# A change to a kernel

A Trainium2 kernel in raw Bass. Each change is traced through the code before it is run; then its result is given, and at the end why.

## The inputs

The reference program's inputs, by name, type and shape:

~~~text
r_dense_features: float32 [2048, 128]
ids: int32 [2048, 26]
tbl_0: float32 [1250, 128]
tbl_1: float32 [1250, 128]
tbl_2: float32 [12500, 128]
tbl_3: float32 [12500, 128]
tbl_4: float32 [12500, 128]
tbl_5: float32 [12500, 128]
tbl_6: float32 [1250, 128]
tbl_7: float32 [1250, 128]
tbl_8: float32 [1000, 128]
tbl_9: float32 [1000, 128]
tbl_10: float32 [1000, 128]
tbl_11: float32 [125000, 128]
tbl_12: float32 [1250, 128]
tbl_13: float32 [1000, 128]
tbl_14: float32 [1250, 128]
tbl_15: float32 [1250, 128]
tbl_16: float32 [12500, 128]
tbl_17: float32 [12500, 128]
tbl_18: float32 [1250, 128]
tbl_19: float32 [1000, 128]
tbl_20: float32 [12500, 128]
tbl_21: float32 [1000, 128]
tbl_22: float32 [12500, 128]
tbl_23: float32 [1250, 128]
tbl_24: float32 [1250, 128]
tbl_25: float32 [1250, 128]
W_top1: float32 [607, 512]
b_top1: float32 [512]
W_top2: float32 [512, 256]
b_top2: float32 [256]
W_top3: float32 [256, 1]
~~~

## The kernel

This version passes the check below.

~~~python
import numpy as np
import concourse.bass as bass
from concourse import mybir
from contextlib import ExitStack
F32 = mybir.dt.float32
F32R = mybir.dt.float32r
I32 = mybir.dt.int32
ACT = mybir.ActivationFunctionType
ALU = mybir.AluOpType
BATCH, DIM, TABLES = 2048, 128, 26
FEATURES = TABLES + 1
HID1, HID2 = 512, 256
PAIRS = FEATURES * (FEATURES - 1) // 2
P = 128
TILE, CHUNK_TILES = P, 2
TILES = BATCH // TILE
CHUNK = TILE * CHUNK_TILES
CHUNKS = BATCH // CHUNK
MEMBERS = 4
GROUPS = TILE // MEMBERS
CHUNK_GROUPS = GROUPS * CHUNK_TILES
GROUP_COLS = MEMBERS * FEATURES
BATCH_GROUPS = 4
GRAM_BATCHES = GROUPS // BATCH_GROUPS
TURNS = [([8, 9], 8), ([10, 13], 8), ([19, 21], 8), ([0, 1], 10)]
PICKED = [f for of_turn, _ in TURNS for f in of_turn]
PARTS_OF = {f: parts for of_turn, parts in TURNS for f in of_turn}
GATHERED = [f for f in range(TABLES) if f not in PICKED]
NT = len(TURNS)
PICK_ITEMS = [(turn, part) for turn, (_, parts) in enumerate(TURNS) for part in range(parts)]
PICKS = len(PICK_ITEMS)
PICK_END = [sum(parts for _, parts in TURNS[:turn + 1]) for turn in range(NT)]
PART_KINDS = sorted(set(PARTS_OF.values()))
PART_AT = {f: sum(PARTS_OF[g] for g in PICKED[:n]) for n, f in enumerate(PICKED)}
ALL_PARTS = sum(PARTS_OF[f] for f in PICKED)
RING = 3
UNIT_SIZES = [4, 4, 4, 3, 3]
NU = len(UNIT_SIZES)
UNIT_END = [sum(UNIT_SIZES[:u + 1]) for u in range(NU)]
UNITS = [GATHERED[UNIT_END[u] - UNIT_SIZES[u]:UNIT_END[u]] for u in range(NU)]
ROW_SLOTS = 5
PLACE = {f: 1 + n for n, f in enumerate(GATHERED + PICKED)}
EMB_SLOTS = 3
SHIFTS = (FEATURES - 1) // 2
PAIR_TILES = 3
PAIR_F = FEATURES // PAIR_TILES
PAIR_ROWS = SHIFTS * PAIR_F
WRAP_F = FEATURES - SHIFTS
H1_TILES, H2_TILES = HID1 // P, HID2 // P
ACCS = H1_TILES + H2_TILES + 1
LAST_K = [PAIR_TILES] * H1_TILES + [H1_TILES - 1] * H2_TILES + [H2_TILES - 1]
MLP_ITEMS = [(acc, k) for acc in range(ACCS) for k in range(LAST_K[acc] + 1)]
SPANS = [(c * CHUNK, CHUNK) for c in range(CHUNKS - 1)] + [((TILES - 2 + j) * TILE, TILE) for j in range(2)]
LAST_Q = len(SPANS) - 2
SCRATCH_DMAS = 2 * MEMBERS
ODD_PICKS, SECOND_PICKS = 5, 20
def merge(*lists):
    keyed = [((n + 0.5) / len(x), i, v) for i, x in enumerate(lists) for n, v in enumerate(x)]
    return [v for _, _, v in sorted(keyed, key=lambda k: k[:2])]
def turn_tables(turn):
    n0 = PICKED.index(TURNS[turn][0][0])
    return range(n0, n0 + len(TURNS[turn][0]))
def columns(event):
    kind, which = event[0], event[1:]
    if kind == "gram":
        return 4 * BATCH_GROUPS * GROUP_COLS
    if kind == "pick":
        return 2 * len(TURNS[PICK_ITEMS[which[1]][0]][0]) * CHUNK
    q, (acc, k) = which
    return (3 if acc < H1_TILES and k > 0 else 4) * SPANS[q][1]
def filler(t):
    gram = [("gram", t - 1, b) for b in range(GRAM_BATCHES)]
    if t % 2:
        c = (t + 1) // 2
        first = ODD_PICKS if t > 1 else SECOND_PICKS
        picks = [("pick", c, n) for n in range(first)] if c < CHUNKS else []
        mlp = [("mlp", (t - 3) // 2, m) for m in MLP_ITEMS] if t > 1 else []
        if t == TILES - 1:
            return gram + mlp + [("mlp", LAST_Q, m) for m in MLP_ITEMS]
        return picks[:2] + gram + merge(mlp, picks[2:])
    c = t // 2
    first = ODD_PICKS if t > 2 else SECOND_PICKS
    return gram + [("pick", c, n) for n in range(first, PICKS)]
def schedule():
    out = []
    for u in range(NU):
        if u < NT:
            out += [("table", n) for n in turn_tables(u)]
        out.append(("unit", 0, u))
        if u < NT:
            out += [("pick", 0, n) for n in range(PICK_END[u - 1] if u else 0, PICK_END[u])]
    for t in range(1, TILES):
        items = filler(t)
        total = sum(columns(x) for x in items)
        done, u = 0, 0
        for x in items:
            out.append(x)
            done += columns(x)
            while u < NU - 1 and done * UNIT_END[-1] >= total * UNIT_END[u]:
                out.append(("unit", t, u))
                u += 1
        out += [("unit", t, v) for v in range(u, NU)]
    out += [("gram", TILES - 1, b) for b in range(GRAM_BATCHES)]
    out += [("mlp", LAST_Q + 1, m) for m in MLP_ITEMS]
    return out
def build(nc, gathered_ids, picked_ids, x_t, x_p, tables, w_pairs, w_dense_a, w_dense_b, b1, w2, b2, w3, eye, row_of, out):
    ids_t = gathered_ids.rearrange("(t p) f -> p t f", p=P)
    picked_ids_c = picked_ids.rearrange("n (c m) -> c n m", m=CHUNK)
    events = schedule()
    scratch = nc.dram_tensor("gram_scratch", [2, FEATURES + SHIFTS, FEATURES, MEMBERS, CHUNK_GROUPS], F32).ap()
    last_scratch = nc.dram_tensor("last_scratch", [2, FEATURES + SHIFTS, FEATURES, MEMBERS, GROUPS], F32).ap()
    with ExitStack() as ctx:
        def sb(name, shape, dt=F32):
            return ctx.enter_context(nc.sbuf_tensor(name, shape, dt))
        def pb(name):
            return ctx.enter_context(nc.psum_tensor(name, [P, 512], F32))
        def sem(name):
            return ctx.enter_context(nc.semaphore(name))
        index = sb("index", [P, TILES, len(GATHERED)], I32)
        rows = sb("rows", [P, ROW_SLOTS, 4, DIM])
        x_tile = sb("x_tile", [P, 2, TILE])
        emb = sb("emb", [P, EMB_SLOTS, GROUPS, FEATURES, MEMBERS])
        halves = sb("halves", [P, 2, ALL_PARTS * DIM], F32R)
        row_sb = sb("row_sb", [P, len(PART_KINDS), max(PART_KINDS)])
        ids_sb = sb("ids_sb", [P, 2, len(PICKED), CHUNK], I32)
        one_hot = sb("one_hot", [P, RING, 2 * CHUNK], F32R)
        gram = sb("gram", [P, MEMBERS, FEATURES, CHUNK_GROUPS])
        raw_pairs = sb("raw_pairs", [PAIR_ROWS, PAIR_TILES, CHUNK])
        pairs = sb("pairs", [PAIR_ROWS, 2, PAIR_TILES, CHUNK], F32R)
        wp = sb("wp", [PAIR_ROWS, 2, PAIR_TILES, HID1], F32R)
        x_mlp = sb("x_mlp", [P, CHUNK])
        wx_sb = sb("wx_sb", [P, HID1])
        w2_sb = sb("w2_sb", [P, H1_TILES, HID2])
        w3_sb = sb("w3_sb", [P, H2_TILES])
        b1_sb = sb("b1_sb", [P, H1_TILES])
        b2_sb = sb("b2_sb", [P, H2_TILES])
        eye_sb = sb("eye_sb", [P, P])
        hidden = sb("hidden", [P, H1_TILES + H2_TILES, CHUNK])
        h1, h2 = hidden[:, 0:H1_TILES], hidden[:, H1_TILES:]
        y_row = h1[0:1, 0, :]
        gram_flat = gram[:].rearrange("r s g q -> r (s g q)")
        tile_cols = MEMBERS * FEATURES * GROUPS
        last_gram = [gram_flat[:, j * tile_cols:(j + 1) * tile_cols].rearrange(
            "r (s g q) -> r s g q", s=MEMBERS, g=FEATURES) for j in range(2)]
        spare = emb[:, EMB_SLOTS - 1].rearrange("d q f s -> d (q f s)")
        raw_tables = []
        for f in PICKED:
            home, first = (spare, TURNS[NT - 1][0][0]) if f in TURNS[NT - 1][0] else (gram_flat, PICKED[0])
            at = (PART_AT[f] - PART_AT[first]) * DIM
            raw_tables.append(home[:, at:at + PARTS_OF[f] * DIM])
        raw_wp = hidden[0:PAIR_ROWS].rearrange("r m n -> r (m n)").rearrange("r (k n) -> r k n", k=PAIR_TILES)
        wxb_at = PART_AT[TURNS[NT - 1][0][0]] * DIM
        wxb_sb = gram_flat[:, wxb_at:wxb_at + HID1]
        unit_ps = [pb(f"unit_ps{i}") for i in range(2)]
        gram_ps = [pb(f"gram_ps{i}") for i in range(2)]
        mlp_ps = [pb(f"mlp_ps{i}") for i in range(2)]
        turn_ps = [pb(f"turn_ps{i}") for i in range(2)]
        index_in = [sem(f"index_in{i}") for i in range(2)]
        ids_in = [[sem(f"ids_in{i}_{k}") for k in range(NT)] for i in range(2)]
        table_in = [sem(f"table_in{n}") for n in range(len(PICKED))]
        high_split, low_split = sem("high_split"), sem("low_split")
        row_in, eye_in, wp_in, weights_in = sem("row_in"), sem("eye_in"), sem("wp_in"), sem("weights_in")
        wp_high, wp_split, dense_summed = sem("wp_high"), sem("wp_split"), sem("dense_summed")
        x_in, x_placed = [sem(f"x_in{i}") for i in range(2)], sem("x_placed")
        gathered = [sem(f"gathered{i}") for i in range(ROW_SLOTS)]
        unit_ready, unit_taken = sem("unit_ready"), sem("unit_taken")
        one_hot_ready, one_hot_used, turn_taken = sem("one_hot_ready"), sem("one_hot_used"), sem("turn_taken")
        gram_ready, gram_taken, scratch_out = sem("gram_ready"), sem("gram_taken"), sem("scratch_out")
        x_mlp_in, pairs_in = sem("x_mlp_in"), [sem(f"pairs_in{k}") for k in range(PAIR_TILES)]
        pairs_high, pairs_split = sem("pairs_high"), sem("pairs_split")
        mlp_ready, mlp_taken, y_out = sem("mlp_ready"), sem("mlp_taken"), sem("y_out")
        WEIGHT_DMAS = 6
        def table_half(half, n):
            at = PART_AT[PICKED[n]] * DIM
            return halves[:, half, at:at + PARTS_OF[PICKED[n]] * DIM]
        def emb_place(t, place, n):
            return emb[:, t % EMB_SLOTS, :, place:place + n, :].rearrange("d q f s -> d f q s")
        def landed(n):
            return 16 * sum(UNIT_SIZES[m % NU] for m in range(n % ROW_SLOTS, n + 1, ROW_SLOTS))
        block = ctx.enter_context(nc.Block())
        @block.sync
        def _(sp):
            def load_ids(c, turn):
                if c >= 2 and turn == 0:
                    sp.wait_ge(one_hot_ready, PICKS * (c - 1))
                n0, n1 = turn_tables(turn)[0], turn_tables(turn)[-1] + 1
                sp.dma_start(ids_sb[:, c % 2, n0:n1, :], picked_ids_c[c][n0:n1].unsqueeze(0).broadcast_to(
                    [P, n1 - n0, CHUNK])).then_inc(ids_in[c % 2][turn], 16)
            def load_table(n):
                f = PICKED[n]
                sp.dma_start(raw_tables[n], tables[f].rearrange("(p r) d -> p (r d)", r=PARTS_OF[f])
                             ).then_inc(table_in[n], 16)
            def load_x(t):
                if t >= 2:
                    sp.wait_ge(x_placed, t - 1)
                sp.dma_start(x_tile[:, t % 2, :], x_t[:, t * TILE:(t + 1) * TILE]).then_inc(x_in[t % 2], 16)
            def write_gram(own, to):
                for s in range(MEMBERS):
                    sp.dma_start(to[0:FEATURES, :, s], own[s:GROUP_COLS:MEMBERS, s]).then_inc(scratch_out, 16)
                    sp.dma_start(to[FEATURES:FEATURES + SHIFTS, WRAP_F:, s],
                                 own[s:MEMBERS * SHIFTS:MEMBERS, s, WRAP_F:]).then_inc(scratch_out, 16)
            def read_pairs(of, groups, col):
                n = MEMBERS * groups
                row = FEATURES * n
                for k in range(PAIR_TILES):
                    first = of[1 + PAIR_F * k, PAIR_F * k, 0, :]
                    src = bass.AP(tensor=first.tensor, offset=first.offset,
                                  ap=[[row, SHIFTS], [row + n, PAIR_F], [1, n]])
                    sp.dma_start(raw_pairs[:, k, col:col + n], src
                                 ).then_inc(pairs_in[k], 16)
            def bounce(c):
                sp.wait_ge(gram_taken, GRAM_BATCHES * CHUNK_TILES * (c + 1))
                write_gram(gram, scratch[c % 2])
                if c:
                    sp.wait_ge(mlp_ready, ACCS * (c - 1) + H1_TILES)
                sp.dma_start(x_mlp[:, :], x_p[:, c * CHUNK:(c + 1) * CHUNK]).then_inc(x_mlp_in, 16)
                sp.wait_ge(scratch_out, 16 * SCRATCH_DMAS * (c + 1))
                read_pairs(scratch[c % 2], CHUNK_GROUPS, 0)
            def bounce_tile(j):
                sp.wait_ge(gram_taken, GRAM_BATCHES * (TILES - 1 + j))
                write_gram(last_gram[j], last_scratch[j])
                if j == 0:
                    sp.wait_ge(mlp_ready, ACCS * (LAST_Q - 1) + H1_TILES)
                    sp.dma_start(x_mlp[:, :], x_p[:, (CHUNKS - 1) * CHUNK:]).then_inc(x_mlp_in, 16)
                sp.wait_ge(scratch_out, 16 * SCRATCH_DMAS * (CHUNKS + j))
                if j == 1:
                    for k in range(PAIR_TILES):
                        sp.wait_ge(pairs_in[k], 16 * CHUNKS)
                read_pairs(last_scratch[j], GROUPS, j * TILE)
            def store(q):
                at, n = SPANS[q]
                sp.wait_ge(mlp_taken, ACCS * (q + 1))
                sp.dma_start(out[0:1, at:at + n], y_row[:, 0:n]).then_inc(y_out, 16)
            sp.dma_start(index[:, 0, :], ids_t[:, 0, :]).then_inc(index_in[0], 16)
            for turn in range(NT):
                for n in turn_tables(turn):
                    load_table(n)
                load_ids(0, turn)
                if turn == 0:
                    sp.dma_start(index[:, 1:, :], ids_t[:, 1:, :]).then_inc(index_in[1], 16)
            for t in range(2):
                load_x(t)
            sp.dma_start(raw_wp, w_pairs).then_inc(wp_in, 16)
            for turn in range(NT):
                load_ids(1, turn)
            for dst, src in ((wx_sb[:], w_dense_a), (wxb_sb, w_dense_b), (w2_sb[:], w2), (w3_sb[:], w3),
                             (b1_sb[:], b1), (b2_sb[:], b2)):
                sp.dma_start(dst, src).then_inc(weights_in, 16)
            for t in range(1, TILES):
                if t + 1 < TILES:
                    load_x(t + 1)
                if t % 2:
                    if (t + 3) // 2 < CHUNKS:
                        for turn in range(NT):
                            load_ids((t + 3) // 2, turn)
                    if t == TILES - 1:
                        bounce_tile(0)
                        store(LAST_Q - 1)
                else:
                    bounce(t // 2 - 1)
                    if t >= 4:
                        store(t // 2 - 2)
            store(LAST_Q)
            bounce_tile(1)
            store(LAST_Q + 1)
            sp.wait_ge(y_out, 16 * len(SPANS))
        @block.gpsimd
        def _(pool):
            for t in range(TILES):
                if t < 2:
                    pool.wait_ge(index_in[t], 16)
                for u, unit in enumerate(UNITS):
                    n = NU * t + u
                    if n >= ROW_SLOTS:
                        pool.wait_ge(unit_ready, n - ROW_SLOTS + 1)
                    for a, f in enumerate(unit):
                        nc.gpsimd.indirect_dma_start(
                            out=rows[:, n % ROW_SLOTS, a, :], out_offset=None, in_=tables[f],
                            in_offset=bass.IndirectOffsetOnAxis(ap=index[:, t, PLACE[f] - 1:PLACE[f]], axis=0),
                        ).then_inc(gathered[n % ROW_SLOTS], 16)
        @block.tensor
        def _(pe):
            def unit(t, u):
                n = NU * t + u
                pe.wait_ge(gathered[n % ROW_SLOTS], landed(n))
                if n >= 2:
                    pe.wait_ge(unit_taken, n - 1)
                for a in range(UNIT_SIZES[u]):
                    last = nc.tensor.transpose(unit_ps[n % 2][:, a * TILE:(a + 1) * TILE],
                                               rows[:, n % ROW_SLOTS, a, :], eye_sb[:, :])
                last.then_inc(unit_ready, 1)
            def gram_batch(t, b):
                if b == 0:
                    pe.wait_ge(unit_taken, NU * (t + 1))
                    pe.wait_ge(x_placed, t + 1)
                    pe.wait_ge(turn_taken, NT * (t // CHUNK_TILES + 1))
                n = GRAM_BATCHES * t + b
                if n >= 2:
                    pe.wait_ge(gram_taken, n - 1)
                for a in range(BATCH_GROUPS):
                    q = b * BATCH_GROUPS + a
                    group = emb[:, t % EMB_SLOTS, q].rearrange("d f s -> d (f s)")
                    last = nc.tensor.matmul(gram_ps[n % 2][0:GROUP_COLS, a * GROUP_COLS:(a + 1) * GROUP_COLS],
                                            group, group, start=True, stop=True)
                last.then_inc(gram_ready, 1)
            def pick(c, n):
                turn, part = PICK_ITEMS[n]
                of_turn, parts = TURNS[turn]
                if part == 0:
                    if c == 0:
                        pe.wait_ge(low_split, turn_tables(turn)[-1] + 1)
                    if NT * c + turn >= 2:
                        pe.wait_ge(turn_taken, NT * c + turn - 1)
                pe.wait_ge(one_hot_ready, PICKS * c + n + 1)
                for a, f in enumerate(of_turn):
                    at = (PART_AT[f] + part) * DIM
                    for half in range(2):
                        last = nc.tensor.matmul(
                            turn_ps[(NT * c + turn) % 2][:, a * CHUNK:(a + 1) * CHUNK], halves[:, half, at:at + DIM],
                            one_hot[:, (PICKS * c + n) % RING, a * CHUNK:(a + 1) * CHUNK],
                            start=(part == 0 and a == 0 and half == 0),
                            stop=(part == parts - 1 and a == len(of_turn) - 1 and half == 1),
                            skip_group_check=True)
                last.then_inc(one_hot_used, 1)
            def products(q, acc, k):
                at, n = SPANS[q]
                col = TILE if q == LAST_Q + 1 else 0
                if acc < H1_TILES:
                    m = slice(acc * P, (acc + 1) * P)
                    if k == 0:
                        return [(wx_sb[:, m], x_mlp[:, col:col + n])]
                    high, low = pairs[:, 0, k - 1, col:col + n], pairs[:, 1, k - 1, col:col + n]
                    return [(wp[:, 0, k - 1, m], high), (wp[:, 0, k - 1, m], low), (wp[:, 1, k - 1, m], high)]
                if acc < H1_TILES + H2_TILES:
                    m = acc - H1_TILES
                    return [(w2_sb[:, k, m * P:(m + 1) * P], h1[:, k, 0:n])]
                return [(w3_sb[:, k:k + 1], h2[:, k, 0:n])]
            def mlp_item(q, acc, k):
                done = ACCS * q
                if acc == 0 and k == 0:
                    pe.wait_ge(x_mlp_in, 16 * (min(q, LAST_Q) + 1))
                    if q == 0:
                        pe.wait_ge(weights_in, 16 * WEIGHT_DMAS)
                        pe.wait_ge(dense_summed, 1)
                        pe.wait_ge(wp_split, 1)
                if acc == 0 and k > 0:
                    pe.wait_ge(pairs_split, PAIR_TILES * q + k)
                if k == 0 and done + acc >= 2:
                    pe.wait_ge(mlp_taken, done + (acc if acc in (H1_TILES, ACCS - 1) else acc - 1))
                n = SPANS[q][1]
                o = mlp_ps[(done + acc) % 2][0:(1 if acc == ACCS - 1 else P), 0:n]
                pieces = products(q, acc, k)
                for i, (lhs, rhs) in enumerate(pieces):
                    last = nc.tensor.matmul(o, lhs, rhs, start=(k == 0 and i == 0),
                                            stop=(k == LAST_K[acc] and i == len(pieces) - 1))
                if k == LAST_K[acc]:
                    last.then_inc(mlp_ready, 1)
            pe.wait_ge(eye_in, 16)
            for kind, *which in events:
                if kind == "unit":
                    unit(*which)
                elif kind == "gram":
                    gram_batch(*which)
                elif kind == "pick":
                    pick(*which)
                elif kind == "mlp":
                    mlp_item(which[0], *which[1])
        @block.scalar
        def _(act):
            def take_unit(t, u):
                n, size = NU * t + u, UNIT_SIZES[u]
                if u == 0:
                    if t == EMB_SLOTS - 1:
                        act.wait_ge(low_split, len(PICKED))
                    if t >= EMB_SLOTS:
                        act.wait_ge(gram_ready, GRAM_BATCHES * (t - EMB_SLOTS + 1))
                act.wait_ge(unit_ready, n + 1)
                nc.scalar.copy(emb_place(t, PLACE[UNITS[u][0]], size),
                               unit_ps[n % 2][:, 0:size * TILE].rearrange("d (f q s) -> d f q s", f=size, s=MEMBERS)
                               ).then_inc(unit_taken, 1)
                if u == NU - 1:
                    act.wait_ge(x_in[t % 2], 16 * (t // 2 + 1))
                    nc.scalar.copy(emb_place(t, 0, 1)[:, 0],
                                   x_tile[:, t % 2, :].rearrange("d (q s) -> d q s", s=MEMBERS)).then_inc(x_placed, 1)
            def take_batch(t, b):
                n = GRAM_BATCHES * t + b
                act.wait_ge(gram_ready, n + 1)
                last = t >= TILES - CHUNK_TILES
                if b == 0 and t % CHUNK_TILES == 0 and t:
                    act.wait_ge(scratch_out, 16 * SCRATCH_DMAS * (t // CHUNK_TILES))
                if n == 0:
                    act.wait_ge(low_split, turn_tables(NT - 1)[0])
                    act.wait_ge(dense_summed, 1)
                to = last_gram[t % CHUNK_TILES] if last else gram
                q0 = b * BATCH_GROUPS + (0 if last else t % CHUNK_TILES * GROUPS)
                nc.scalar.copy(to[0:GROUP_COLS, :, :, q0:q0 + BATCH_GROUPS],
                               gram_ps[n % 2][0:GROUP_COLS, 0:BATCH_GROUPS * GROUP_COLS].rearrange(
                                   "r (q g s) -> r s g q", q=BATCH_GROUPS, s=MEMBERS)).then_inc(gram_taken, 1)
            def take_turn(c, turn):
                size, place = len(TURNS[turn][0]), PLACE[TURNS[turn][0][0]]
                act.wait_ge(one_hot_used, PICKS * c + PICK_END[turn])
                if c == 1 and turn == 0:
                    act.wait_ge(low_split, len(PICKED))
                if c and turn == 0:
                    act.wait_ge(gram_ready, GRAM_BATCHES * (CHUNK_TILES * c + 2 - EMB_SLOTS))
                src = turn_ps[(NT * c + turn) % 2][:, 0:size * CHUNK].rearrange(
                    "d (f j q s) -> d f j q s", f=size, j=CHUNK_TILES, s=MEMBERS)
                for j in range(CHUNK_TILES):
                    last = nc.scalar.copy(emb_place(CHUNK_TILES * c + j, place, size), src[:, :, j])
                last.then_inc(turn_taken, 1)
            def take_acc(q, acc):
                act.wait_ge(mlp_ready, ACCS * q + acc + 1)
                n = SPANS[q][1]
                src = mlp_ps[(ACCS * q + acc) % 2]
                if acc == 0 and q:
                    act.wait_ge(y_out, 16 * q)
                if acc == 0 and q == 0:
                    act.wait_ge(wp_split, 1)
                if acc < H1_TILES:
                    nc.scalar.activation(h1[:, acc, 0:n], src[:, 0:n], ACT.Relu,
                                         bias=b1_sb[:, acc:acc + 1]).then_inc(mlp_taken, 1)
                elif acc < ACCS - 1:
                    m = acc - H1_TILES
                    nc.scalar.activation(h2[:, m, 0:n], src[:, 0:n], ACT.Relu,
                                         bias=b2_sb[:, m:m + 1]).then_inc(mlp_taken, 1)
                else:
                    nc.scalar.copy(y_row[:, 0:n], src[0:1, 0:n]).then_inc(mlp_taken, 1)
            act.dma_start(row_sb[:], row_of).then_inc(row_in, 16)
            act.dma_start(eye_sb[:, :], eye).then_inc(eye_in, 16)
            def cast_table(n):
                act.wait_ge(table_in[n], 16)
                nc.scalar.copy(table_half(0, n), raw_tables[n]).then_inc(high_split, 1)
            for kind, *which in events:
                if kind == "table":
                    cast_table(*which)
                elif kind == "unit":
                    take_unit(*which)
                elif kind == "gram":
                    take_batch(*which)
                elif kind == "pick" and which[1] + 1 in PICK_END:
                    take_turn(which[0], PICK_END.index(which[1] + 1))
                elif kind == "mlp" and which[1][1] == LAST_K[which[1][0]]:
                    take_acc(which[0], which[1][0])
        @block.vector
        def _(dve):
            def build_one_hots(c, first=0, end=PICKS):
                for n in range(first, end):
                    turn, part = PICK_ITEMS[n]
                    of_turn, parts = TURNS[turn]
                    if part == 0:
                        dve.wait_ge(ids_in[c % 2][turn], 16 * (c // 2 + 1))
                    i = PICKS * c + n
                    if i >= RING:
                        dve.wait_ge(one_hot_used, i + 1 - RING)
                    n0, n1 = turn_tables(turn)[0], turn_tables(turn)[-1] + 1
                    kind = PART_KINDS.index(parts)
                    nc.vector.tensor_scalar(
                        one_hot[:, i % RING, 0:(n1 - n0) * CHUNK],
                        ids_sb[:, c % 2, n0:n1, :].rearrange("p a m -> p (a m)"),
                        row_sb[:, kind, part:part + 1], None, ALU.is_equal).then_inc(one_hot_ready, 1)
            def split_tables(turn):
                for n in turn_tables(turn):
                    dve.wait_ge(high_split, n + 1)
                    nc.vector.tensor_tensor(table_half(1, n), raw_tables[n],
                                            table_half(0, n).bitcast(F32), ALU.subtract).then_inc(low_split, 1)
            def split_pairs(q):
                n = SPANS[q][1]
                col = TILE if q == LAST_Q + 1 else 0
                for k in range(PAIR_TILES):
                    whole, high = raw_pairs[:, k, col:col + n], pairs[:, 0, k, col:col + n]
                    dve.wait_ge(pairs_in[k], 16 * (q + 1))
                    nc.vector.tensor_copy(high, whole).then_inc(pairs_high, 1)
                    dve.wait_ge(pairs_high, PAIR_TILES * q + k + 1)
                    nc.vector.tensor_tensor(pairs[:, 1, k, col:col + n], whole, high.bitcast(F32),
                                            ALU.subtract).then_inc(pairs_split, 1)
            dve.wait_ge(row_in, 16)
            build_one_hots(0, 0, RING)
            for turn in range(NT):
                split_tables(turn)
                build_one_hots(0, PICK_END[turn - 1] if turn else RING, PICK_END[turn])
            dve.wait_ge(weights_in, 16 * WEIGHT_DMAS)
            nc.vector.tensor_tensor(wx_sb[:, :], wx_sb[:, :], wxb_sb, ALU.add).then_inc(dense_summed, 1)
            dve.wait_ge(wp_in, 16)
            nc.vector.tensor_copy(wp[:, 0], raw_wp).then_inc(wp_high, 1)
            dve.wait_ge(wp_high, 1)
            nc.vector.tensor_tensor(wp[:, 1], raw_wp, wp[:, 0].bitcast(F32),
                                    ALU.subtract).then_inc(wp_split, 1)
            build_one_hots(1)
            for c in range(2, CHUNKS):
                split_pairs(c - 2)
                build_one_hots(c)
            for q in range(CHUNKS - 2, len(SPANS)):
                split_pairs(q)
def pair_rows():
    feature_at = [0] + [1 + f for f in GATHERED + PICKED]
    index = {}
    for i in range(FEATURES):
        for j in range(i + 1, FEATURES):
            index[i, j] = len(index)
    found = np.zeros((PAIR_ROWS, PAIR_TILES), np.int64)
    for k in range(PAIR_TILES):
        for d in range(SHIFTS):
            for n in range(PAIR_F):
                f = PAIR_F * k + n
                a, b = feature_at[f], feature_at[(f + d + 1) % FEATURES]
                found[d * PAIR_F + n, k] = index[min(a, b), max(a, b)]
    return found
def sample_order():
    order = []
    for at, n in SPANS:
        order += [at + MEMBERS * q + s for s in range(MEMBERS) for q in range(n // MEMBERS)]
    return np.array(order)
def kernel(**inputs):
    import concourse.bacc as bacc
    from concourse.bass_utils import run_bass_kernel_spmd
    a = {k: np.ascontiguousarray(v) for k, v in inputs.items()}
    w1 = a["W_top1"]
    order = sample_order()
    row_of = np.zeros((P, len(PART_KINDS), max(PART_KINDS)), np.float32)
    for kind, parts in enumerate(PART_KINDS):
        row_of[:, kind, :parts] = np.arange(P * parts).reshape(P, parts)
    arrays = {
        "gathered_ids": np.ascontiguousarray(a["ids"][:, GATHERED]),
        "picked_ids": np.ascontiguousarray(a["ids"][:, PICKED].T),
        "x_t": np.ascontiguousarray(a["r_dense_features"].T),
        "x_p": np.ascontiguousarray(a["r_dense_features"][order].T),
        "w_pairs": np.ascontiguousarray(w1[DIM:DIM + PAIRS][pair_rows()]),
        "w_dense_a": np.ascontiguousarray(w1[:DIM]),
        "w_dense_b": np.ascontiguousarray(w1[DIM + PAIRS:]),
        "b1": np.ascontiguousarray(a["b_top1"].reshape(H1_TILES, P).T),
        "w2": np.ascontiguousarray(a["W_top2"].reshape(H1_TILES, P, HID2).transpose(1, 0, 2)),
        "b2": np.ascontiguousarray(a["b_top2"].reshape(H2_TILES, P).T),
        "w3": np.ascontiguousarray(a["W_top3"].reshape(H2_TILES, P).T),
        "eye": np.eye(P, dtype=np.float32),
        "row_of": row_of,
    }
    for f in range(TABLES):
        table = a[f"tbl_{f}"]
        if f in PICKED:
            blank = np.zeros((P * PARTS_OF[f] - table.shape[0], DIM), np.float32)
            table = np.concatenate([table, blank])
        arrays[f"tbl_{f}"] = table
    nc = bacc.Bacc("TRN2", target_bir_lowering=False, num_devices=1)
    ap = {k: nc.dram_tensor(k, v.shape, mybir.dt.from_np(v.dtype), kind="ExternalInput").ap()
          for k, v in arrays.items()}
    out = nc.dram_tensor("y", (1, BATCH), F32, kind="ExternalOutput").ap()
    build(nc, ap["gathered_ids"], ap["picked_ids"], ap["x_t"], ap["x_p"], [ap[f"tbl_{f}"] for f in range(TABLES)],
          ap["w_pairs"], ap["w_dense_a"], ap["w_dense_b"], ap["b1"], ap["w2"], ap["b2"], ap["w3"], ap["eye"],
          ap["row_of"], out)
    r = run_bass_kernel_spmd(nc, [arrays], core_ids=[0])
    y = np.asarray(r.results[0]["y"]).reshape(BATCH)
    return y[np.argsort(order)].reshape(BATCH, 1)
~~~

## The check

Each version is built for the chip and then run in the instruction-level simulator with its race detector on. The run must end, and the outputs must be finite and agree with the reference within bounds. A version can fail by a data race, a semaphore race, a deadlock, NaN or inf, wrong values, a read of memory that it has not written, or a refusal by the build. The simulator fills memory that was never written with NaN and refuses most reads of bytes that still belong to an earlier tile.

## Change 1, to the kernel above

~~~diff
--- before.py
+++ after.py
@@ -33,7 +33,8 @@
 PART_KINDS = sorted(set(PARTS_OF.values()))
 PART_AT = {f: sum(PARTS_OF[g] for g in PICKED[:n]) for n, f in enumerate(PICKED)}
 ALL_PARTS = sum(PARTS_OF[f] for f in PICKED)
-RING = 3
+RING = 4
+ID_SLOTS = 6
 UNIT_SIZES = [4, 4, 4, 3, 3]
 NU = len(UNIT_SIZES)
 UNIT_END = [sum(UNIT_SIZES[:u + 1]) for u in range(NU)]
@@ -54,6 +55,9 @@
 LAST_Q = len(SPANS) - 2
 SCRATCH_DMAS = 2 * MEMBERS
 ODD_PICKS, SECOND_PICKS = 5, 20
+L1_ITEMS = [(acc, k) for acc, k in MLP_ITEMS if acc < H1_TILES]
+L2_ITEMS = [(acc, k) for acc, k in MLP_ITEMS if H1_TILES <= acc < ACCS - 1]
+L3_ITEMS = [(acc, k) for acc, k in MLP_ITEMS if acc == ACCS - 1]
 def merge(*lists):
     keyed = [((n + 0.5) / len(x), i, v) for i, x in enumerate(lists) for n, v in enumerate(x)]
     return [v for _, _, v in sorted(keyed, key=lambda k: k[:2])]
@@ -62,33 +66,40 @@
     return range(n0, n0 + len(TURNS[turn][0]))
 def columns(event):
     kind, which = event[0], event[1:]
+    if kind == "pairs":
+        return 0
     if kind == "gram":
         return 4 * BATCH_GROUPS * GROUP_COLS
     if kind == "pick":
         return 2 * len(TURNS[PICK_ITEMS[which[1]][0]][0]) * CHUNK
     q, (acc, k) = which
     return (3 if acc < H1_TILES and k > 0 else 4) * SPANS[q][1]
+def layers(q):
+    return [[("mlp", q, m) for m in of_layer] for of_layer in (L1_ITEMS, L2_ITEMS, L3_ITEMS)]
 def filler(t):
     gram = [("gram", t - 1, b) for b in range(GRAM_BATCHES)]
-    if t % 2:
-        c = (t + 1) // 2
-        first = ODD_PICKS if t > 1 else SECOND_PICKS
-        picks = [("pick", c, n) for n in range(first)] if c < CHUNKS else []
-        mlp = [("mlp", (t - 3) // 2, m) for m in MLP_ITEMS] if t > 1 else []
-        if t == TILES - 1:
-            return gram + mlp + [("mlp", LAST_Q, m) for m in MLP_ITEMS]
-        return picks[:2] + gram + merge(mlp, picks[2:])
-    c = t // 2
-    first = ODD_PICKS if t > 2 else SECOND_PICKS
-    return gram + [("pick", c, n) for n in range(first, PICKS)]
+    if t % 2 == 0:
+        first = ODD_PICKS if t > 2 else SECOND_PICKS
+        picks = [("pick", t // 2, n) for n in range(first, PICKS)]
+        return picks[:2] + gram + picks[2:]
+    c = (t + 1) // 2
+    first = ODD_PICKS if t > 1 else SECOND_PICKS
+    picks = [("pick", c, n) for n in range(first)] if c < CHUNKS else []
+    if t == 1:
+        return picks[:2] + gram + picks[2:]
+    q = (t - 3) // 2
+    one, two, three = layers(q)
+    split = [("pairs", q, k) for k in range(PAIR_TILES)]
+    return picks[:1] + split + gram + one + picks[1:3] + two + picks[3:] + three
 def schedule():
-    out = []
+    out = [("table", n) for n in turn_tables(0)]
     for u in range(NU):
-        if u < NT:
-            out += [("table", n) for n in turn_tables(u)]
         out.append(("unit", 0, u))
         if u < NT:
-            out += [("pick", 0, n) for n in range(PICK_END[u - 1] if u else 0, PICK_END[u])]
+            picks = [("pick", 0, n) for n in range(PICK_END[u - 1] if u else 0, PICK_END[u])]
+            tables = [("table", n) for n in turn_tables(u + 1)] if u + 1 < NT else []
+            out += picks[:2] + tables + picks[2:]
+    out.append(("weights",))
     for t in range(1, TILES):
         items = filler(t)
         total = sum(columns(x) for x in items)
@@ -100,9 +111,15 @@
                 out.append(("unit", t, u))
                 u += 1
         out += [("unit", t, v) for v in range(u, NU)]
-    out += [("gram", TILES - 1, b) for b in range(GRAM_BATCHES)]
-    out += [("mlp", LAST_Q + 1, m) for m in MLP_ITEMS]
+    out += [("gram", TILES - 1, b) for b in range(GRAM_BATCHES)] + [("write",)]
+    for q in range(LAST_Q, LAST_Q + 2):
+        out += [("pairs", q, k) for k in range(PAIR_TILES)] + sum(layers(q), [])
     return out
+def one_hots_at(event):
+    if event[0] != "pick":
+        return []
+    i = PICKS * event[1] + event[2] + RING
+    return [i] if i < PICKS * CHUNKS else []
 def build(nc, gathered_ids, picked_ids, x_t, x_p, tables, w_pairs, w_dense_a, w_dense_b, b1, w2, b2, w3, eye, row_of, out):
     ids_t = gathered_ids.rearrange("(t p) f -> p t f", p=P)
     picked_ids_c = picked_ids.rearrange("n (c m) -> c n m", m=CHUNK)
@@ -122,7 +139,7 @@
         emb = sb("emb", [P, EMB_SLOTS, GROUPS, FEATURES, MEMBERS])
         halves = sb("halves", [P, 2, ALL_PARTS * DIM], F32R)
         row_sb = sb("row_sb", [P, len(PART_KINDS), max(PART_KINDS)])
-        ids_sb = sb("ids_sb", [P, 2, len(PICKED), CHUNK], I32)
+        ids_sb = sb("ids_sb", [P, ID_SLOTS, 2 * CHUNK], I32)
         one_hot = sb("one_hot", [P, RING, 2 * CHUNK], F32R)
         gram = sb("gram", [P, MEMBERS, FEATURES, CHUNK_GROUPS])
         raw_pairs = sb("raw_pairs", [PAIR_ROWS, PAIR_TILES, CHUNK])
@@ -156,7 +173,7 @@
         mlp_ps = [pb(f"mlp_ps{i}") for i in range(2)]
         turn_ps = [pb(f"turn_ps{i}") for i in range(2)]
         index_in = [sem(f"index_in{i}") for i in range(2)]
-        ids_in = [[sem(f"ids_in{i}_{k}") for k in range(NT)] for i in range(2)]
+        ids_in = [sem(f"ids_in{i}") for i in range(ID_SLOTS)]
         table_in = [sem(f"table_in{n}") for n in range(len(PICKED))]
         high_split, low_split = sem("high_split"), sem("low_split")
         row_in, eye_in, wp_in, weights_in = sem("row_in"), sem("eye_in"), sem("wp_in"), sem("weights_in")
@@ -177,15 +194,23 @@
             return emb[:, t % EMB_SLOTS, :, place:place + n, :].rearrange("d q f s -> d f q s")
         def landed(n):
             return 16 * sum(UNIT_SIZES[m % NU] for m in range(n % ROW_SLOTS, n + 1, ROW_SLOTS))
+        def write_members(engine, own, to, members):
+            for s in members:
+                engine.dma_start(to[0:FEATURES, :, s], own[s:GROUP_COLS:MEMBERS, s]).then_inc(scratch_out, 16)
+                engine.dma_start(to[FEATURES:, WRAP_F:, s],
+                                 own[s:MEMBERS * SHIFTS:MEMBERS, s, WRAP_F:]).then_inc(scratch_out, 16)
         block = ctx.enter_context(nc.Block())
         @block.sync
         def _(sp):
             def load_ids(c, turn):
-                if c >= 2 and turn == 0:
-                    sp.wait_ge(one_hot_ready, PICKS * (c - 1))
+                n = NT * c + turn
+                if n >= ID_SLOTS:
+                    before, of = divmod(n - ID_SLOTS, NT)
+                    sp.wait_ge(one_hot_ready, PICKS * before + PICK_END[of])
                 n0, n1 = turn_tables(turn)[0], turn_tables(turn)[-1] + 1
-                sp.dma_start(ids_sb[:, c % 2, n0:n1, :], picked_ids_c[c][n0:n1].unsqueeze(0).broadcast_to(
-                    [P, n1 - n0, CHUNK])).then_inc(ids_in[c % 2][turn], 16)
+                sp.dma_start(ids_sb[:, n % ID_SLOTS, :].rearrange("p (a m) -> p a m", m=CHUNK),
+                             picked_ids_c[c][n0:n1].unsqueeze(0).broadcast_to([P, n1 - n0, CHUNK])
+                             ).then_inc(ids_in[n % ID_SLOTS], 16)
             def load_table(n):
                 f = PICKED[n]
                 sp.dma_start(raw_tables[n], tables[f].rearrange("(p r) d -> p (r d)", r=PARTS_OF[f])
@@ -194,11 +219,6 @@
                 if t >= 2:
                     sp.wait_ge(x_placed, t - 1)
                 sp.dma_start(x_tile[:, t % 2, :], x_t[:, t * TILE:(t + 1) * TILE]).then_inc(x_in[t % 2], 16)
-            def write_gram(own, to):
-                for s in range(MEMBERS):
-                    sp.dma_start(to[0:FEATURES, :, s], own[s:GROUP_COLS:MEMBERS, s]).then_inc(scratch_out, 16)
-                    sp.dma_start(to[FEATURES:FEATURES + SHIFTS, WRAP_F:, s],
-                                 own[s:MEMBERS * SHIFTS:MEMBERS, s, WRAP_F:]).then_inc(scratch_out, 16)
             def read_pairs(of, groups, col):
                 n = MEMBERS * groups
                 row = FEATURES * n
@@ -210,7 +230,7 @@
                                  ).then_inc(pairs_in[k], 16)
             def bounce(c):
                 sp.wait_ge(gram_taken, GRAM_BATCHES * CHUNK_TILES * (c + 1))
-                write_gram(gram, scratch[c % 2])
+                write_members(sp, gram, scratch[c % 2], range(MEMBERS))
                 if c:
                     sp.wait_ge(mlp_ready, ACCS * (c - 1) + H1_TILES)
                 sp.dma_start(x_mlp[:, :], x_p[:, c * CHUNK:(c + 1) * CHUNK]).then_inc(x_mlp_in, 16)
@@ -218,7 +238,7 @@
                 read_pairs(scratch[c % 2], CHUNK_GROUPS, 0)
             def bounce_tile(j):
                 sp.wait_ge(gram_taken, GRAM_BATCHES * (TILES - 1 + j))
-                write_gram(last_gram[j], last_scratch[j])
+                write_members(sp, last_gram[j], last_scratch[j], range(2) if j else range(MEMBERS))
                 if j == 0:
                     sp.wait_ge(mlp_ready, ACCS * (LAST_Q - 1) + H1_TILES)
                     sp.dma_start(x_mlp[:, :], x_p[:, (CHUNKS - 1) * CHUNK:]).then_inc(x_mlp_in, 16)
@@ -241,8 +261,8 @@
             for t in range(2):
                 load_x(t)
             sp.dma_start(raw_wp, w_pairs).then_inc(wp_in, 16)
-            for turn in range(NT):
-                load_ids(1, turn)
+            for n in range(NT, ID_SLOTS):
+                load_ids(*divmod(n, NT))
             for dst, src in ((wx_sb[:], w_dense_a), (wxb_sb, w_dense_b), (w2_sb[:], w2), (w3_sb[:], w3),
                              (b1_sb[:], b1), (b2_sb[:], b2)):
                 sp.dma_start(dst, src).then_inc(weights_in, 16)
@@ -250,9 +270,9 @@
                 if t + 1 < TILES:
                     load_x(t + 1)
                 if t % 2:
-                    if (t + 3) // 2 < CHUNKS:
-                        for turn in range(NT):
-                            load_ids((t + 3) // 2, turn)
+                    if t < TILES - 3:
+                        load_ids((t + 1) // 2, NT - 2)
+                        load_ids((t + 1) // 2, NT - 1)
                     if t == TILES - 1:
                         bounce_tile(0)
                         store(LAST_Q - 1)
@@ -260,8 +280,11 @@
                     bounce(t // 2 - 1)
                     if t >= 4:
                         store(t // 2 - 2)
+                    if t // 2 + 1 < CHUNKS:
+                        load_ids(t // 2 + 1, 0)
+                        load_ids(t // 2 + 1, 1)
+            bounce_tile(1)
             store(LAST_Q)
-            bounce_tile(1)
             store(LAST_Q + 1)
             sp.wait_ge(y_out, 16 * len(SPANS))
         @block.gpsimd
@@ -441,56 +464,57 @@
                     take_turn(which[0], PICK_END.index(which[1] + 1))
                 elif kind == "mlp" and which[1][1] == LAST_K[which[1][0]]:
                     take_acc(which[0], which[1][0])
+                elif kind == "write":
+                    act.wait_ge(gram_taken, GRAM_BATCHES * TILES)
+                    write_members(act, last_gram[1], last_scratch[1], range(2, MEMBERS))
         @block.vector
         def _(dve):
-            def build_one_hots(c, first=0, end=PICKS):
-                for n in range(first, end):
-                    turn, part = PICK_ITEMS[n]
-                    of_turn, parts = TURNS[turn]
-                    if part == 0:
-                        dve.wait_ge(ids_in[c % 2][turn], 16 * (c // 2 + 1))
-                    i = PICKS * c + n
-                    if i >= RING:
-                        dve.wait_ge(one_hot_used, i + 1 - RING)
-                    n0, n1 = turn_tables(turn)[0], turn_tables(turn)[-1] + 1
-                    kind = PART_KINDS.index(parts)
-                    nc.vector.tensor_scalar(
-                        one_hot[:, i % RING, 0:(n1 - n0) * CHUNK],
-                        ids_sb[:, c % 2, n0:n1, :].rearrange("p a m -> p (a m)"),
-                        row_sb[:, kind, part:part + 1], None, ALU.is_equal).then_inc(one_hot_ready, 1)
-            def split_tables(turn):
-                for n in turn_tables(turn):
-                    dve.wait_ge(high_split, n + 1)
-                    nc.vector.tensor_tensor(table_half(1, n), raw_tables[n],
-                                            table_half(0, n).bitcast(F32), ALU.subtract).then_inc(low_split, 1)
-            def split_pairs(q):
+            def build_one_hot(i):
+                c, n = divmod(i, PICKS)
+                turn, part = PICK_ITEMS[n]
+                of_turn, parts = TURNS[turn]
+                slot = (NT * c + turn) % ID_SLOTS
+                if part == 0:
+                    dve.wait_ge(ids_in[slot], 16 * ((NT * c + turn) // ID_SLOTS + 1))
+                if i >= RING:
+                    dve.wait_ge(one_hot_used, i + 1 - RING)
+                size = len(of_turn) * CHUNK
+                kind = PART_KINDS.index(parts)
+                nc.vector.tensor_scalar(one_hot[:, i % RING, 0:size], ids_sb[:, slot, 0:size],
+                                        row_sb[:, kind, part:part + 1], None, ALU.is_equal).then_inc(one_hot_ready, 1)
+            def split_table(n):
+                dve.wait_ge(high_split, n + 1)
+                nc.vector.tensor_tensor(table_half(1, n), raw_tables[n],
+                                        table_half(0, n).bitcast(F32), ALU.subtract).then_inc(low_split, 1)
+            def split_weights():
+                dve.wait_ge(weights_in, 16 * WEIGHT_DMAS)
+                nc.vector.tensor_tensor(wx_sb[:, :], wx_sb[:, :], wxb_sb, ALU.add).then_inc(dense_summed, 1)
+                dve.wait_ge(wp_in, 16)
+                nc.vector.tensor_copy(wp[:, 0], raw_wp).then_inc(wp_high, 1)
+                dve.wait_ge(wp_high, 1)
+                nc.vector.tensor_tensor(wp[:, 1], raw_wp, wp[:, 0].bitcast(F32),
+                                        ALU.subtract).then_inc(wp_split, 1)
+            def split_pairs(q, k):
                 n = SPANS[q][1]
                 col = TILE if q == LAST_Q + 1 else 0
-                for k in range(PAIR_TILES):
-                    whole, high = raw_pairs[:, k, col:col + n], pairs[:, 0, k, col:col + n]
-                    dve.wait_ge(pairs_in[k], 16 * (q + 1))
-                    nc.vector.tensor_copy(high, whole).then_inc(pairs_high, 1)
-                    dve.wait_ge(pairs_high, PAIR_TILES * q + k + 1)
-                    nc.vector.tensor_tensor(pairs[:, 1, k, col:col + n], whole, high.bitcast(F32),
-                                            ALU.subtract).then_inc(pairs_split, 1)
+                whole, high = raw_pairs[:, k, col:col + n], pairs[:, 0, k, col:col + n]
+                dve.wait_ge(pairs_in[k], 16 * (q + 1))
+                nc.vector.tensor_copy(high, whole).then_inc(pairs_high, 1)
+                dve.wait_ge(pairs_high, PAIR_TILES * q + k + 1)
+                nc.vector.tensor_tensor(pairs[:, 1, k, col:col + n], whole, high.bitcast(F32),
+                                        ALU.subtract).then_inc(pairs_split, 1)
             dve.wait_ge(row_in, 16)
-            build_one_hots(0, 0, RING)
-            for turn in range(NT):
-                split_tables(turn)
-                build_one_hots(0, PICK_END[turn - 1] if turn else RING, PICK_END[turn])
-            dve.wait_ge(weights_in, 16 * WEIGHT_DMAS)
-            nc.vector.tensor_tensor(wx_sb[:, :], wx_sb[:, :], wxb_sb, ALU.add).then_inc(dense_summed, 1)
-            dve.wait_ge(wp_in, 16)
-            nc.vector.tensor_copy(wp[:, 0], raw_wp).then_inc(wp_high, 1)
-            dve.wait_ge(wp_high, 1)
-            nc.vector.tensor_tensor(wp[:, 1], raw_wp, wp[:, 0].bitcast(F32),
-                                    ALU.subtract).then_inc(wp_split, 1)
-            build_one_hots(1)
-            for c in range(2, CHUNKS):
-                split_pairs(c - 2)
-                build_one_hots(c)
-            for q in range(CHUNKS - 2, len(SPANS)):
-                split_pairs(q)
+            for i in range(RING):
+                build_one_hot(i)
+            for event in events:
+                for i in one_hots_at(event):
+                    build_one_hot(i)
+                if event[0] == "table":
+                    split_table(event[1])
+                elif event[0] == "weights":
+                    split_weights()
+                elif event[0] == "pairs":
+                    split_pairs(*event[1:])
 def pair_rows():
     feature_at = [0] + [1 + f for f in GATHERED + PICKED]
     index = {}
~~~

### Trace

1. The hunks, in order.
- `RING` 3→4; new `ID_SLOTS = 6`; new `L1_ITEMS`, `L2_ITEMS`, `L3_ITEMS`.
- `columns`, `layers`, `filler`, `schedule`: new events "pairs", "weights", "write"; picks, grams and MLP layers are reordered.
- `one_hots_at`: the DVE builds one-hot i+RING at pick i.
- `ids_sb` becomes `[P, 6, 512]`; `ids_in` becomes one semaphore per slot.
- `write_members` replaces `write_gram`; the engine and the members are parameters.
- `load_ids` has a new slot, wait and destination.
- `bounce` and `bounce_tile` use `write_members`; `bounce_tile(1)` writes only members 0 and 1.
- SP prologue and loop: new places for `load_ids`; `bounce_tile(1)` moves before `store(LAST_Q)`.
- ACT: "write" issues members 2 and 3.
- DVE: the fixed program becomes an event loop.

2. Constants. TILES = 2048/128 = 16 and CHUNKS = 8. PICKED has 8 tables in NT = 4 turns of 2. PICKS = 8+8+8+10 = 34, with PICK_END = [8, 16, 24, 34]. SPANS has 7+2 = 9 entries, so LAST_Q = 7.

3. Space. `ids_sb` goes from 2·8·256·4 = 16384 bytes per partition to 6·512·4 = 12288. `one_hot` grows by one slot of 512·4 = 2048. The net is 2048 bytes less.

4. Operand shapes. `ids_sb[:, slot, 0:size]` has size 512 for every turn, the same width as the one-hot output. The DMA view `"p (a m) -> p a m"` with m = 256 gives [128, 2, 256], equal to the broadcast source. `to[FEATURES:, WRAP_F:, s]` reaches the end of a dimension of FEATURES+SHIFTS, the same rows as before. These close.

5. The one-hot ring. The first four are built directly. At pick i the DVE builds i+4 after `dve.wait_ge(one_hot_used, i + 1 - RING)` for the new index, which asks for i+1 used. That is the completion of pick i, so slot (i+4)%4 has been read. Last index: i+4 < 272 leaves 271 as the last one built. PE waits on `one_hot_ready` at PICKS*c+n+1. Every one-hot is built once and in order, provided that the ids arrive.

6. Start-up order. DVE builds 0..3, splits tables 0 and 1, builds 4 and 5 at picks 0 and 1, then splits turn 1's tables. ACT casts tables in the same event order, before `take_turn(0, 0)`. PE's pick(0,0) waits for `low_split` 2, which follows those casts and needs no later pick. No cycle appears. `("weights",)` follows the last picks of chunk 0, and ACT's first `take_batch` waits for `dense_summed`, whose DMAs SP issues with no dependence on that batch.

7. Pairs. `split_pairs(q, k)` overwrites `pairs` for q-1. Is PE finished with them? `bounce(q)` waits for `mlp_ready` at ACCS*(q-1)+H1_TILES before `read_pairs`, and DVE waits for `pairs_in[k]`. Layer 1 of q-1 has therefore read both halves. This also protects `raw_pairs`. For q = 8 the columns are 128 to 255, disjoint from q = 7's. It closes.

8. Which ids loads are issued? The prologue calls `load_ids(0, turn)` for four turns, and `for n in range(NT, ID_SLOTS): load_ids(*divmod(n, NT))` gives n = 4 and 5, which are (1,0) and (1,1).
Even trips: `if t // 2 + 1 < CHUNKS` loads turns 0 and 1 of chunk t//2+1. t = 2 gives chunk 2; t = 12 gives chunk 7; t = 14 gives 8 < 8, false.
Odd trips: `if t < TILES - 3` loads turns NT-2 = 2 and NT-1 = 3 of chunk (t+1)//2. t = 1 gives chunk 1; t = 3 gives chunk 2; t = 11 gives chunk 6.

9. Trip t = 13: TILES - 3 is 13 and 13 < 13 is false. Chunk (13+1)//2 = 7 is the one this trip would load. Trip t = 15 fails the condition too. Does another line load (7,2) and (7,3)? The prologue stops at n = 5 and the even trips touch only turns 0 and 1. Global turns 30 and 31 are never loaded.

10. Does anything wait for them? For chunk 7, turn 2, the global turn is 4·7+2 = 30 and its slot is 30 % 6 = 0. The DVE line `dve.wait_ge(ids_in[slot], 16 * ((NT * c + turn) // ID_SLOTS + 1))` asks for 16·(5+1) = 96. Loads into slot 0 are global turns 0, 6, 12, 18 and 24: five DMAs, 80. No other instruction increments `ids_in[0]`, so the wait can never be met.
Is that one-hot really built? It is (7,16), i = 34·7+16 = 254, built at pick 250 = (7,12). `filler(14)` contains chunk 7 picks from ODD_PICKS = 5 to 33, so the event exists and the wait is emitted.

11. What follows from the stall. DVE stops. PE runs picks up to (7,15) and stops at (7,16), waiting for `one_hot_ready` 255. ACT stops at a later PE product. SP cannot finish its final `y_out` wait of 16·9. No engine can add the missing 16.

12. Could an earlier stall or race come first? The slot-reuse wait for n = 10, (2,2), names n-6 = 4, (1,0): `one_hot_ready` 34+8 = 42. All readers of that slot have finished, and DVE has passed the slot's earlier wait, so the semaphore is not raised early. At t = 2, SP issues (2,0) after `bounce(0)`, which needs gram 1. DVE first needs (2,0) for i = 68, at pick (1,30), which follows gram 1 in `filler(2)`. At t = 4, `store(0)` needs MLP 0, finished in tile 3's events. No middle-trip cycle appears.

13. The shared `scratch_out`. ACT's "write" adds four DMAs on a second queue, while SP in `bounce_tile(0)` waits for 16·8·8 = 1024. ACT waits only for `gram_taken` 128, which does not depend on SP passing the 1024 wait. ACT's increments could thus help to meet it: a semaphore race. The Trainium skill's DMA page describes the same hazard for DMAs in flight that share one semaphore. Is it reached? Tile 15's first gram waits for `turn_taken` NT*8 = 32, and `take_turn(7, 2)` needs the picks stalled in step 11. Therefore `gram_taken` never reaches 128 and "write" is never issued.

14. Moving `bounce_tile(1)` ahead of `store(LAST_Q)` creates no cycle by itself: ACT issues "write" before the MLP of q = 7, whose first `take_acc` needs only store 6, issued earlier.

15. Ranking. The missing loads of global turns 30 and 31 are certain on every schedule and stop the kernel in tile 14's work. The `scratch_out` weakness lies beyond that stall. The forecast is a hang, with DVE at `ids_in[0]` wanting 96 and holding 80.

Verdict before the run: it deadlocks (chance of passing: 3 in 100).

### Result

The version deadlocked.

~~~text
DeadlockException: Deadlock detected!
simulate(): machine quiescent with 45 timeline(s) still parked — deadlock:
  core 0 I-1215: parked on SemWait { wait: SyncWait { sync_type: semaphore, id: 133, ant_name: Some("unit_ready"), wait_mode: sem_ge_imm, wait_value: Some(73), wait_reg: None }, receive_overhead_ns: 8 }
  core 0 I-270: parked on SemWait { wait: SyncWait { sync_type: semaphore, id: 139, ant_name: Some("gram_taken"), wait_mode: sem_ge_imm, wait_value: Some(120), wait_reg: None }, receive_overhead_ns: 0 }
  core 0 I-3922: parked on SemWait { wait: SyncWait { sync_type: semaphore, id: 135, ant_name: Some("one_hot_ready"), wait_mode: sem_ge_imm, wait_value: Some(255), wait_reg: None }, receive_overhead_ns: 29 }
~~~

## Trying a fix

Steps 8 to 11 found this: `I-3922`, parked on `one_hot_ready` at 255, is PE before pick (7, 16). Turns 30 and 31 need their loads at t = 13. Step 13's `scratch_out` race then becomes reachable, so "write" must follow the 1024 counted increments.

~~~diff
--- before.py
+++ after.py
@@ -271,5 +271,5 @@
                     load_x(t + 1)
                 if t % 2:
-                    if t < TILES - 3:
+                    if t < TILES - 1:
                         load_ids((t + 1) // 2, NT - 2)
                         load_ids((t + 1) // 2, NT - 1)
@@ -467,4 +467,5 @@
                 elif kind == "write":
                     act.wait_ge(gram_taken, GRAM_BATCHES * TILES)
+                    act.wait_ge(scratch_out, 16 * SCRATCH_DMAS * CHUNKS)
                     write_members(act, last_gram[1], last_scratch[1], range(2, MEMBERS))
         @block.vector
~~~

Trip 13 now loads (7, 2) and (7, 3), so `ids_in[0]` reaches 96; trip 15 still loads nothing. Their reuse waits, 212 and 220, are met by earlier picks. The added ACT wait needs only the eight writes that `bounce_tile(0)` issues before its MLP wait, so no cycle forms, and ACT's increments follow those SP counts. The main risk is a further fault in the last tile's reordered work, which the deadlock kept from running. Chance of passing: 90 in 100.

The patched version passed the check.

The pass confirms that the loads at t = 13 end the deadlock; it was not run on a chip. The patch cures the fault. The hunk with the ACT wait is not proven necessary. It gives up some overlap: ACT holds members 2 and 3, and its later work, until the writes of `bounce_tile(0)` land. A separate semaphore for tile 15's writes would avoid that.

## Why change 1 failed

The code gives the rule: a wait can pass only if enough increments are ever issued, and slot 0's wait needs six DMAs where five exist. Before the change, each odd trip that loaded ids took all four turns of a chunk, up to chunk 7.

A chip would hang at the same wait, since nothing can supply the missing 16 (not run).

For `scratch_out`, an uncounted increment is safe only when ordered after the wait or after the increments that it counted. Before the change, SP alone issued these writes, in order with its own waits.

The trace in hindsight. Steps 8 to 10 decided it and hold. The message confirms the `one_hot_ready` value of step 11. It also bears out step 12, because the parked values belong to the chunk 7 stall and not to an earlier cycle.

Step 13's race on the shared `scratch_out` was never reported by a run: the first stopped before "write", and the patched version orders ACT's increments after those that SP's wait counts. The count supports it: with the loads restored and without the ACT wait, ACT may add up to 64 that nothing orders after either SP's wait or the increments that it counts.

To carry over. When loads are redistributed over loop trips, list every (chunk, turn) that the trips issue up to the last, and compare 16 times the DMA count per slot semaphore with the largest value waited for.
